# Set-up order on the Scalar and Vector engines: absolute weight sum, FFN sign weights, and entry into the first image

A Trainium2 kernel in raw Bass, reviewed for correctness before it was run.

## The reference

~~~python
import numpy as np
import jax
import jax.numpy as jnp
def _softmax(x, axis=-1):
    return jax.nn.softmax(x, axis=axis)
def _gelu(x):
    return jax.nn.gelu(x, approximate=True)
def _silu(x):
    return jax.nn.silu(x)
def _sigmoid(x):
    return jax.nn.sigmoid(x)
def _layernorm(x, axis=-1, eps=1e-05):
    m = jnp.mean(x, axis=axis, keepdims=True)
    v = jnp.var(x, axis=axis, keepdims=True)
    return (x - m) / jnp.sqrt(v + eps)
def _scatter_add(tgt, idx, src, axis=0):
    return tgt.at[idx].add(src)
def _segment_sum(src, seg, n):
    return jax.ops.segment_sum(src, seg, n)
kernel_name = 'mk_conv_attn_hybrid_d2_conv_nchw512_r2_f0da52'
def setup_inputs(seed: int=0):
    np.random.seed(seed)
    _w = jnp.asarray
    def _rec_inputs():
        import jax
        import jax.numpy as jnp
        _gk = jax.random.key(seed)
        x = 7.22e-05 + 1 * jax.random.normal(jax.random.fold_in(_gk, 1), (16, 256, 32, 32), jnp.float32)
        return x
    x = _rec_inputs()
    def _L0_conv_setup():
        import jax, jax.numpy as jnp
        import numpy as np
        GROUPS = 8
        EPS = 1e-05
        def group_norm(x, w, b, groups=GROUPS, eps=EPS):
            B, C, H, W = x.shape
            xg = x.reshape(B, groups, C // groups, H, W)
            mean = xg.mean(axis=(2, 3, 4), keepdims=True)
            var = xg.var(axis=(2, 3, 4), keepdims=True)
            xg = (xg - mean) * jax.lax.rsqrt(var + eps)
            x = xg.reshape(B, C, H, W)
            return x * w[None, :, None, None] + b[None, :, None, None]
        key = jax.random.key(seed)
        ks = jax.random.split(key, 7)
        C = 256
        x = jax.random.normal(ks[0], (16, C, 32, 32), dtype=jnp.float32)
        norm_w = jnp.ones((C,), dtype=jnp.float32)
        norm_b = jnp.zeros((C,), dtype=jnp.float32)
        s = 1.0 / np.sqrt(C)
        qkv_w = jax.random.uniform(ks[1], (3 * C, C), jnp.float32, -s, s)
        qkv_b = jax.random.uniform(ks[2], (3 * C,), jnp.float32, -s, s)
        proj_w = jax.random.uniform(ks[3], (C, C), jnp.float32, -s, s)
        proj_b = jax.random.uniform(ks[4], (C,), jnp.float32, -s, s)
        return {'x': x, 'norm_w': norm_w, 'norm_b': norm_b, 'qkv_w': qkv_w, 'qkv_b': qkv_b, 'proj_w': proj_w, 'proj_b': proj_b}
    _L0_conv_all = _L0_conv_setup()
    _L0_conv_in = {k: v for k, v in _L0_conv_all.items() if k in ('norm_w', 'norm_b', 'qkv_w', 'qkv_b', 'proj_w', 'proj_b')}
    del _L0_conv_all
    def _L1_attn_setup():
        import jax, jax.numpy as jnp
        import numpy as np
        EPS = 1e-12
        key = jax.random.key(seed)
        x = jax.random.normal(key, (8, 1024, 256), dtype=jnp.float32)
        return {'x': x}
    _L1_attn_all = _L1_attn_setup()
    _L1_attn_in = {k: v for k, v in _L1_attn_all.items() if k in ()}
    del _L1_attn_all
    def _L1_ffn_setup():
        import jax, jax.numpy as jnp
        import numpy as np
        IN_FEATURES = 256
        FEATURES = 256
        BATCH, SEQ = (8, 4096)
        def _ste(x_orig, y_proc):
            return x_orig + jax.lax.stop_gradient(y_proc - x_orig)
        key = jax.random.key(seed)
        kx, kw = jax.random.split(key)
        x = jax.random.normal(kx, (BATCH, SEQ, IN_FEATURES), dtype=jnp.float32)
        weight = jax.random.normal(kw, (IN_FEATURES, FEATURES), dtype=jnp.float32) / np.sqrt(IN_FEATURES)
        bias = jnp.zeros((FEATURES,), dtype=jnp.float32)
        return {'x': x, 'weight': weight, 'bias': bias}
    _L1_ffn_all = _L1_ffn_setup()
    _L1_ffn_in = {k: v for k, v in _L1_ffn_all.items() if k in ('weight', 'bias')}
    del _L1_ffn_all
    return {'x': x, 'L0_conv_norm_w': _L0_conv_in['norm_w'], 'L0_conv_norm_b': _L0_conv_in['norm_b'], 'L0_conv_qkv_w': _L0_conv_in['qkv_w'], 'L0_conv_qkv_b': _L0_conv_in['qkv_b'], 'L0_conv_proj_w': _L0_conv_in['proj_w'], 'L0_conv_proj_b': _L0_conv_in['proj_b'], 'L1_ffn_weight': _L1_ffn_in['weight'], 'L1_ffn_bias': _L1_ffn_in['bias']}
def reference(x, L0_conv_norm_w, L0_conv_norm_b, L0_conv_qkv_w, L0_conv_qkv_b, L0_conv_proj_w, L0_conv_proj_b, L1_ffn_weight, L1_ffn_bias):
    import jax
    import jax.numpy as jnp
    def _L0_conv_ref(x, norm_w, norm_b, qkv_w, qkv_b, proj_w, proj_b):
        import jax, jax.numpy as jnp
        import numpy as np
        GROUPS = 8
        EPS = 1e-05
        def group_norm(x, w, b, groups=GROUPS, eps=EPS):
            B, C, H, W = x.shape
            xg = x.reshape(B, groups, C // groups, H, W)
            mean = xg.mean(axis=(2, 3, 4), keepdims=True)
            var = xg.var(axis=(2, 3, 4), keepdims=True)
            xg = (xg - mean) * jax.lax.rsqrt(var + eps)
            x = xg.reshape(B, C, H, W)
            return x * w[None, :, None, None] + b[None, :, None, None]
        B, C, H, W = x.shape
        h_in = x
        xn = group_norm(x, norm_w, norm_b)
        qkv = jnp.einsum('oc,bchw->bohw', qkv_w, xn) + qkv_b[None, :, None, None]
        q, k, v = jnp.split(qkv, 3, axis=1)
        q = q.reshape(B, C, H * W)
        k = k.reshape(B, C, H * W)
        v = v.reshape(B, C, H * W)
        attn = jnp.einsum('bci,bcj->bij', q, k) / jnp.sqrt(jnp.asarray(C, x.dtype))
        attn = jax.nn.softmax(attn, axis=-1)
        out = jnp.einsum('bij,bcj->bci', attn, v).reshape(B, C, H, W)
        out = jnp.einsum('oc,bchw->bohw', proj_w, out) + proj_b[None, :, None, None]
        return h_in + out
    def _L1_attn_ref(x):
        import jax, jax.numpy as jnp
        import numpy as np
        EPS = 1e-12
        xn = x / (jnp.linalg.norm(x, axis=-1, keepdims=True) + EPS)
        scores = jnp.einsum('bid,bjd->bij', xn, xn)
        scores = scores * scores
        weights = jax.nn.softmax(scores, axis=-1)
        context = jnp.einsum('bij,bjd->bid', weights, x)
        return context
    def _L1_ffn_ref(x, weight, bias):
        import jax, jax.numpy as jnp
        import numpy as np
        IN_FEATURES = 256
        FEATURES = 256
        BATCH, SEQ = (8, 4096)
        def _ste(x_orig, y_proc):
            return x_orig + jax.lax.stop_gradient(y_proc - x_orig)
        weight_centered = weight - jnp.mean(weight)
        weight_bin = jnp.sign(weight_centered)
        weight_bin_ste = _ste(weight, weight_bin)
        scale_gamma = jnp.mean(jnp.abs(weight))
        effective_weight = weight_bin_ste * scale_gamma
        y = jnp.dot(x, effective_weight) + bias
        act_clipped = jnp.clip(y, -1.0, 1.0)
        quant_dequant = jnp.round(act_clipped * 7.0) / 7.0
        return _ste(y, quant_dequant)
    def _gn(v, G=32, eps=1e-05):
        B_, C_, H_, W_ = v.shape
        g = v.reshape(B_, G, C_ // G, H_, W_)
        m = jnp.mean(g, axis=(2, 3, 4), keepdims=True)
        s = jnp.var(g, axis=(2, 3, 4), keepdims=True)
        return ((g - m) / jnp.sqrt(s + eps)).reshape(v.shape)
    def _ln_c(v, eps=1e-06):
        m = jnp.mean(v, axis=1, keepdims=True)
        s = jnp.var(v, axis=1, keepdims=True)
        return (v - m) / jnp.sqrt(s + eps)
    def _ln_t(v, eps=1e-05):
        m = jnp.mean(v, axis=-1, keepdims=True)
        s = jnp.var(v, axis=-1, keepdims=True)
        return (v - m) / jnp.sqrt(s + eps)
    def _to_tokens(v):
        B_, C_, H_, W_ = v.shape
        return v.reshape(B_, C_, H_ * W_).transpose(0, 2, 1)
    def _from_tokens(t, like):
        B_, C_, H_, W_ = like.shape
        return t.transpose(0, 2, 1).reshape(B_, C_, H_, W_)
    x = _L0_conv_ref(x, L0_conv_norm_w, L0_conv_norm_b, L0_conv_qkv_w, L0_conv_qkv_b, L0_conv_proj_w, L0_conv_proj_b)
    t = _to_tokens(x)
    t = t + _L1_attn_ref(_ln_t(t))
    t = t + _L1_ffn_ref(_ln_t(t), L1_ffn_weight, L1_ffn_bias)
    x = _from_tokens(t, x)
    return x
_drawn_inputs = setup_inputs
def setup_inputs(seed=0):
    import zlib
    import numpy as np
    out = dict(_drawn_inputs(seed))
    spreads = {'L0_conv_norm_w': (1.0, 0.6), 'L0_conv_norm_b': (0.0, 0.1), 'L1_ffn_bias': (0.0, 0.1)}
    factors = {}
    for name, (base, spread) in spreads.items():
        noise = np.random.default_rng([zlib.crc32(name.encode()), seed]).standard_normal(out[name].shape)
        drawn = base * np.exp(spread * noise) if base else spread * noise
        out[name] = jnp.asarray(drawn.astype(out[name].dtype))
    for name, factor in factors.items():
        out[name] = (out[name] * factor).astype(out[name].dtype)
    return out
~~~

## The kernel before

This version passed the check below.

Parts that the change does not touch are left out, as marked.

~~~python
from contextlib import ExitStack
import concourse.bass as bass
from concourse import mybir
F32 = mybir.dt.float32
F32R = mybir.dt.float32r
ALU = mybir.AluOpType
ACT = mybir.ActivationFunctionType
AX = mybir.AxisListType
P = 128
BANK = 512
GROUPS = 8
GN_EPS = 1e-5
LN_EPS = 1e-5
NORM_EPS = 1e-12
LEVELS = 7.0
ROUND = 1.5 * 2.0 ** 23
def build(nc, x, norm_w, norm_b, qkv_w, qkv_b, proj_w, proj_b, ffn_w, ffn_b, out):
    B, C, H, W = x.shape
    N = H * W
    KC = C // P
    NT = N // P
    HALF = N // 2
    HT = NT // 2
    DEEP = 4
    PARTS = [(J, 0, (J + 1) * P) for J in range(NT - 1)] + [(NT - 1, 0, HALF), (NT - 1, HALF, N)]
    NP = len(PARTS)
# ... lines 27 to 30 left out
    with ExitStack() as ctx:
        def sb(name, shape, dt=F32):
            return ctx.enter_context(nc.sbuf_tensor(name, shape, dt))
        def ps(name, shape):
            return ctx.enter_context(nc.psum_tensor(name, shape, F32))
        def sem(name):
            return ctx.enter_context(nc.semaphore(name))
# ... lines 38 to 56 left out
        qkv_b_c = sb("qkv_b_c", [P, 3 * KC])
        w_sum = sb("w_sum", [P, 2])
        w_mean = sb("w_mean", [P, 2])
        x_raw = sb("x_raw", [P, KC, N])
# ... lines 61 to 113 left out
        proj_ld = ln2[:, 0:KC, :]
        ffn_ld = ln2[:, KC:2 * KC, :]
        above = ln2[:, 2 * KC:3 * KC, :]
        below = ln2[:, 3 * KC:4 * KC, :]
        projT = expo[:, 0, 0:KC * C].rearrange("p (t c) -> p t c", c=C)
        bv_wide = expo[:, 1, 0:KC * P].rearrange("p (t c) -> p t c", c=P)
        abs_w = x_tok[:, 0:KC, :]
        wide = [ps("wide0", [P, N]), ps("wide1", [P, N])]
        turn = ps("turn", [P, N])
        narrow = [ps("narrow0", [P, BANK]), ps("narrow1", [P, BANK])]
        out1 = [narrow[0]] * (NT - 2) + [wide[0][:, BANK:N], wide[1][:, BANK:N]]
        out2 = [narrow[0], narrow[1], wide[0][:, 0:BANK], wide[1][:, 0:BANK]]
        qkv_loaded = sem("qkv_loaded")
        norm_loaded = sem("norm_loaded")
        ffn_loaded = sem("ffn_loaded")
        consts_made = sem("consts_made")
        prep_pe = sem("prep_pe")
        prep_act = sem("prep_act")
        prep_dve = sem("prep_dve")
        x_loaded = [sem("x_loaded0"), sem("x_loaded1")]
        gn_stats_made = sem("gn_stats_made")
# ... lines 135 to 202 left out
        QKV_LOADS, NORM_LOADS, FFN_LOADS = 16 * 3, 16 * 2, 16 * 3
        block = ctx.enter_context(nc.Block())
        y_wide = [[wide[hf][:, m * HALF:(m + 1) * HALF] for m in range(KC)] for hf in range(2)]
        PLACES = dict(ln2T=[turn, turn], y=y_wide, tT=[turn, turn])
        LAST = dict(ln2T=[turn, wide[1]], y=[y_wide[0], [narrow[0][:, :], narrow[1][:, :]]], tT=[turn, wide[1]])
# ... lines 208 to 211 left out
        def turned(J):
            first = J % 2 * BANK if J <= HT else 0
            return turn[:, first:first + J * P]
        @block.sync
        def _(sp):
# ... lines 217 to 223 left out
            with nc.allow_non_contiguous_dma("columns of biases, once"):
# ... lines 225 to 228 left out
                sp.dma_start(norm_b_c[:, :], norm_b.rearrange("(k p) -> p k", p=P)).then_inc(norm_loaded, 16)
                sp.dma_start(ffn_ld, ffn_w.rearrange("(t p) c -> p t c", p=P)).then_inc(ffn_loaded, 16)
                sp.dma_start(ffn_b_c[:, :], ffn_b.rearrange("(k p) -> p k", p=P)).then_inc(ffn_loaded, 16)
                sp.dma_start(out_bias[:, :], proj_b.rearrange("(a c) -> a c", a=1).broadcast_to([P, C])
                             ).then_inc(ffn_loaded, 16)
            def reload(b):
                sp.wait_ge(xT_up, 2 * b)
# ... lines 236 to 248 left out
        def _(pe):
            def three(parts, outs, first=True, last=True):
# ... lines 251 to 253 left out
                return mm
            def prepare():
                pe.wait_ge(qkv_loaded, QKV_LOADS)
                for j in range(KC):
                    for i in range(KC):
                        mm = pe.transpose(turn[:, j * C + i * P:j * C + (i + 1) * P],
                                          proj_ld[:, i, tile(j)], ident[:, :])
                mm.then_inc(prep_pe, 1)
                for k in range(KC):
                    for o in range(KC):
# ... lines 264 to 266 left out
                for k in range(KC):
                    for o in range(KC):
                        mm = pe.matmul(narrow[1][:, k:k + 1], qkv_ld[:, KC + o, tile(k)], qkv_b_c[:, o:o + 1],
                                       start=o == 0, stop=o == KC - 1)
                mm.then_inc(prep_pe, 1)
                pe.wait_ge(prep_act, 1)
                for k in range(KC):
                    for o in range(KC):
                        mm = pe.matmul(wide[1][:, k * C:(k + 1) * C], qkv_ld[:, 2 * KC + o, tile(k)], projT[:, o, :],
                                       start=o == 0, stop=o == KC - 1)
                mm.then_inc(prep_pe, 1)
                pe.wait_ge(prep_dve, 2)
                for o in range(KC):
                    mm = pe.matmul(narrow[0][:, 0:C], bv_wide[:, o, :], projT[:, o, :],
                                   start=o == 0, stop=o == KC - 1)
                mm.then_inc(prep_pe, 1)
                pe.wait_ge(prep_dve, 3)
                pe.wait_ge(prep_act, 2)
                pe.wait_ge(prep_dve, 4)
                pe.matmul(narrow[1][:, 8:10], ones[:, :], w_sum[:, :], start=True, stop=True).then_inc(prep_pe, 1)
            def group_means(b):
                pe.wait_ge(gn_rows, 2 * b + 2)
# ... lines 289 to 294 left out
            def x_by_tokens(b, g):
                if g:
                    pe.wait_ge(xT_made, 2 * b + 1)
                for t in range(HT):
                    for k in range(KC):
                        mm = pe.transpose(turn[:, t * C + k * P:t * C + (k + 1) * P],
                                          x_raw[:, k, tile(HT * g + t)], ident[:, :])
                mm.then_inc(xT_up, 1)
# ... lines 303 to 344 left out
            def turn_e1(b, n):
# ... lines 346 to 348 left out
                for j in range(NT):
                    mm = pe.transpose(turn[:, tile(j)], expo[:, n % DEEP, tile(j)], ident[:, :])
                mm.then_inc(eT_up, 1)
            def product1(b, n):
# ... lines 353 to 422 left out
            def ffn(f, hf, places=PLACES):
                pe.wait_ge(ln2T_made, 2 * f + hf + 1)
                for m in range(KC):
                    for k in range(KC):
                        for part in (tokT_lo, tokT_hi):
                            mm = pe.matmul(places["y"][hf][m], sign_w[:, k, tile(m)],
                                           part[:, k, hf * HALF:(hf + 1) * HALF],
                                           start=k == 0 and part is tokT_lo, stop=k == KC - 1 and part is tokT_hi)
                mm.then_inc(y_up, 1)
            def turn_t(f, hf, places=PLACES):
# ... lines 433 to 437 left out
            def front(b, f, more):
                for k in range(KC):
                    pe.wait_ge(x_loaded[k], 16 * b + 16)
                if f is not None:
                    pe.wait_ge(pT_made, (NT - 1) * f + NT - 1)
                x_by_tokens(b, 0)
                if f is not None:
                    pe.wait_ge(t2_made, NT * f + NT - 1)
                queries(b, 0)
                x_by_tokens(b, 1)
                if f is not None:
                    pe.wait_ge(t2_made, NT * f + NT)
                else:
                    pe.wait_ge(prep_dve, 8)
                queries(b, 1)
                if f is not None:
                    pe.wait_ge(xT_made, 2 * b + 2)
                    turn_ln2(f, 0)
                else:
                    pe.wait_ge(prep_dve, 11)
                values(b, 0)
                values(b, 1)
                if f is not None:
                    pe.wait_ge(a_made, 2 * b + 1)
                    ffn(f, 0)
                    turn_ln2(f, 1)
                values(b, 2)
                values(b, 3)
                if f is not None:
                    pe.wait_ge(a_made, 2 * b + 2)
                    ffn(f, 1)
                    turn_t(f, 0)
                    pe.wait_ge(y_made, 4 * f + 2)
                scores1(b, 0)
                if f is not None:
                    pe.wait_ge(out_made, 2 * f + 1)
                    turn_t(f, 1)
                    pe.wait_ge(y_made, 4 * f + 4)
                scores1(b, 1)
                if f is not None:
                    pe.wait_ge(out_made, 2 * f + 2)
                else:
                    pe.wait_ge(xT_made, 2 * b + 2)
                turn_e1(b, 0)
                for s in range(1, NT + 1):
                    if s + 1 < NT:
                        scores1(b, s + 1)
                    if more and s == 3:
                        group_vars(b + 1)
                    if s < NT:
                        turn_e1(b, s)
                    else:
                        scores2(b, 0)
                        scores2(b, 1)
                    product1(b, s - 1)
                    if more and s == 2:
                        group_means(b + 1)
                    if more and s == 3:
                        pe.wait_ge(gn_var, b + 2)
                    if s >= 3:
                        turn_cos(b, s - 3)
                for u in range(2, NP):
                    J = PARTS[u][0]
                    if J in (5, 6):
                        turn_cos(b, J + 1)
                    scores2(b, u)
                    if 2 <= J < NT - 1:
                        turn_e2(b, J - 1)
                turn_e2(b, NT - 2)
            def back(b):
                product2(b, 0)
                turn_e2(b, NT - 1)
                for n in range(1, NT):
                    product2(b, n)
            pe.wait_ge(consts_made, 3)
            group_means(0)
            group_vars(0)
            prepare()
            pe.wait_ge(prep_dve, 6)
            front(0, None, True)
            with pe.Fori(1, B - 1) as b:
                back(b - 1)
                front(b, b - 1, True)
            back(B - 2)
            front(B - 1, B - 2, False)
            f = B - 1
            product2(f, 0)
            turn_e2(f, NT - 1)
            for n in range(1, NT - 2):
                product2(f, n)
            pe.wait_ge(pT_made, (NT - 1) * B)
            turn_ln2(f, 0, LAST)
            product2(f, NT - 2)
            product2(f, NT - 1)
            pe.wait_ge(t2_made, NT * f + NT - 1)
            ffn(f, 0, LAST)
            turn_t(f, 0, LAST)
            turn_ln2(f, 1, LAST)
            ffn(f, 1, LAST)
            turn_t(f, 1, LAST)
        @block.scalar
        def _(act):
            def prepare():
                act.wait_ge(prep_pe, 1)
                act.activation(projT, turn[:, 0:KC * C].rearrange("p (t c) -> p t c", c=C), ACT.Copy
                               ).then_inc(prep_act, 1)
                act.wait_ge(ffn_loaded, FFN_LOADS)
                act.activation(abs_w, ffn_ld, ACT.Abs, accum_out=w_sum[:, 1:2]).then_inc(prep_act, 1)
            def normalise(b, k, again):
                act.wait_ge(gn_scale, b + 1)
                if again and k == 0:
                    act.wait_ge(xn_lo_made, KC * b)
                act.activation(x_norm[:, k], x_raw[:, k], ACT.Identity, bias=gn_b[:, k:k + 1],
                               scale=gn_a[:, k:k + 1]).then_inc(xn_made, 1)
            def norm_hi(b, k, again):
                act.wait_ge(xn_made, KC * b + k + 1)
                if again:
                    act.wait_ge(s1_up, NT * b)
                act.activation(xn_hi[:, k], x_norm[:, k], ACT.Copy).then_inc(xn_hi_made, 1)
            def query_hi(b, m):
                act.wait_ge(a_up, 2 * b + m + 1)
                act.activation(a_hi[:, m], wide[m][:, :], ACT.Identity, bias=a_bias[:, m:m + 1]
                               ).then_inc(a_hi_made, 1)
            def value_hi(b, p):
                act.wait_ge(v_up, 4 * b + p + 1)
                act.activation(v[:, 2 * p:2 * p + 2, 0:C],
                               narrow[p % 2][:, :].rearrange("p (t c) -> p t c", t=2), ACT.Copy
                               ).then_inc(v_hi_made, 1)
            def exp1(b, n):
                act.wait_ge(max_made, NT * b + n + 1)
                if n >= DEEP:
                    act.wait_ge(eT_up, NT * b + n - DEEP + 1)
                act.activation(expo[:, n % DEEP], wide[n % 2][:, :], ACT.Exp, bias=neg_max[:, n:n + 1],
                               accum_out=row_sum1[:, n:n + 1]).then_inc(e1_made, 1)
            def e1T_hi(b, n):
                act.wait_ge(eT_up, NT * b + n + 1)
                if n >= 2:
                    act.wait_ge(pv1_up, NT * b + n - 1)
                act.activation(eT_hi[:, n % 2], turn[:, :], ACT.Copy).then_inc(eT_hi_made, 1)
            def layer_norm1(b, n):
                i, r = NT * b + n, n % 2
                act.wait_ge(ln1_scale, i + 1)
                if n >= 2:
                    act.wait_ge(val_made, i - 1)
                act.activation(ln_x[:, r], tok[:, n], ACT.Identity, bias=ln_shift[:, n:n + 1],
                               scale=ln_r[:, n:n + 1]).then_inc(ln1_made, 1)
                act.wait_ge(ln1_made, i + 1)
                act.activation(val[:, n, 0:C], ln_x[:, r], ACT.Copy).then_inc(val_hi_made, 1)
            def layer_norm2(b, n):
                i, r = NT * b + n, n % 2
                act.wait_ge(ln2_scale, i + 1)
                act.activation(ln2[:, n], tok[:, n], ACT.Identity, bias=ln2_shift[:, n:n + 1],
                               scale=ln2_r[:, n:n + 1]).then_inc(ln2_made, 1)
            def cosT_hi(b, n):
                act.wait_ge(cosT_up, NT * b + n + 1)
                act.activation(tokT_hi[:, :, tile(n)], narrow[1][:, 0:C].rearrange("p (k t) -> p k t", k=KC),
                               ACT.Copy).then_inc(cosT_hi_made, 1)
            def exp2(b, u):
                J, c0, c1 = PARTS[u]
                act.wait_ge(s2_up, NP * b + u + 1)
                if J >= DEEP:
                    act.wait_ge(p_made, (NT - 1) * b + J - DEEP + 1)
                if J > DEEP:
                    act.wait_ge(pT_up, (NT - 1) * b + J - DEEP)
                e = expo[:, J % DEEP, c0:c1]
                act.activation(e, wide[J % 2][:, offset(J) + c0:offset(J) + c1], ACT.Square).then_inc(sq2_made, 1)
                act.wait_ge(sq2_made, NP * b + u + 1)
                act.activation(e, e, ACT.Exp).then_inc(e2_made, 1)
            def ln2T_hi(f, hf, places=PLACES):
                act.wait_ge(ln2T_up, 2 * f + hf + 1)
                act.activation(tokT_hi[:, :, hf * HALF:(hf + 1) * HALF],
                               places["ln2T"][hf][:, :].rearrange("p (k t) -> p k t", k=KC), ACT.Copy
                               ).then_inc(ln2T_hi_made, 1)
            def ffn_out(f, hf, reuse, places=PLACES):
                act.wait_ge(y_up, 2 * f + hf + 1)
                if reuse:
                    act.wait_ge(stored[hf], 16 * f)
                for m in range(KC):
                    act.activation(y_sb[:, hf, m], places["y"][hf][m], ACT.Identity,
                                   bias=ffn_b_c[:, m:m + 1], scale=w_mean[:, 1:2]).then_inc(y_made, 1)
            def front(b, f, more, reuse=True):
                query_hi(b, 0)
                query_hi(b, 1)
                if f is not None:
                    ln2T_hi(f, 0)
                value_hi(b, 0)
                value_hi(b, 1)
                if f is not None:
                    ln2T_hi(f, 1)
                    ffn_out(f, 0, reuse)
                value_hi(b, 2)
                value_hi(b, 3)
                if f is not None:
                    ffn_out(f, 1, reuse)
                exp1(b, 0)
                e1T_hi(b, 0)
                exp1(b, 1)
                for s in range(1, NT + 1):
                    if s >= 4:
                        cosT_hi(b, s - 4)
                    if s < NT:
                        e1T_hi(b, s)
                    if s + 1 < NT:
                        exp1(b, s + 1)
                    if s >= 2:
                        layer_norm1(b, s - 2)
                    if more and s in (4, 5):
                        normalise(b + 1, s - 4, again=True)
                    if s == NT - 1:
                        exp2(b, 0)
                        exp2(b, 1)
                cosT_hi(b, 5)
                for u in range(2, NP):
                    J = PARTS[u][0]
                    if J in (4, 6):
                        cosT_hi(b, J // 2 + 4)
                    exp2(b, u)
                    if J == 3:
                        layer_norm1(b, NT - 1)
            def back(b, more):
                if more:
                    for k in range(KC):
                        norm_hi(b + 1, k, again=True)
                for n in range(NT):
                    layer_norm2(b, n)
            prepare()
            for k in range(KC):
                normalise(0, k, False)
                norm_hi(0, k, False)
            act.wait_ge(prep_dve, 11)
            front(0, None, True)
            back(0, True)
            front(1, 0, True, reuse=False)
            with act.Fori(2, B - 1) as b:
                back(b - 1, True)
                front(b, b - 1, True)
            back(B - 2, True)
            front(B - 1, B - 2, False)
            f = B - 1
            for n in range(NT - 3):
                layer_norm2(f, n)
            ln2T_hi(f, 0, LAST)
            for n in range(NT - 3, NT):
                layer_norm2(f, n)
            ffn_out(f, 0, True, LAST)
            ln2T_hi(f, 1, LAST)
            ffn_out(f, 1, True, LAST)
        @block.vector
        def _(dve):
            def aside(semaphore, value):
                dve.wait_ge(semaphore, value)
                dve.memset(carrier[:, :], 0.0)
            def first_norm_lo(k):
                dve.wait_ge(xn_hi_made, k + 1)
                dve.tensor_sub(xn_lo[:, k], x_norm[:, k], xn_hi[:, k].bitcast(F32)).then_inc(xn_lo_made, 1)
            def prepare():
                dve.wait_ge(consts_made, 3)
                dve.tensor_copy(val[:, :, C:C + 2], ones[:, 0:2 * NT].rearrange("p (t c) -> p t c", c=2)
                                ).then_inc(prep_dve, 1)
                dve.wait_ge(qkv_loaded, QKV_LOADS)
                for o in range(KC):
                    last = dve.tensor_scalar(bv_wide[:, o, :], ones[:, :], qkv_b_c[:, 2 * KC + o:2 * KC + o + 1],
                                             None, ALU.mult)
                last.then_inc(prep_dve, 1)
                dve.wait_ge(ffn_loaded, FFN_LOADS)
                dve.tensor_reduce(w_sum[:, 0:1], ffn_ld, AX.XY, ALU.add).then_inc(prep_dve, 1)
                first_norm_lo(0)
                dve.wait_ge(prep_pe, 2)
                dve.tensor_scalar(a_bias[:, :], narrow[1][:, 0:KC], scale, None, ALU.mult).then_inc(prep_dve, 1)
                g = wide[0][:, 0:KC * C].rearrange("p (k c) -> p k c", k=KC)
                dve.tensor_scalar(qk_hi[:, :, :], g, scale, None, ALU.mult).then_inc(prep_dve, 1)
                dve.wait_ge(prep_dve, 5)
                dve.scalar_tensor_tensor(qk_lo[:, :, :], g, scale, qk_hi[:, :, :].bitcast(F32),
                                         ALU.mult, ALU.subtract).then_inc(prep_dve, 1)
                first_norm_lo(1)
                dve.wait_ge(prep_pe, 3)
                g = wide[1][:, 0:KC * C].rearrange("p (k c) -> p k c", k=KC)
                dve.tensor_copy(pv_hi[:, :, :], g).then_inc(prep_dve, 1)
                dve.wait_ge(prep_dve, 7)
                dve.tensor_sub(pv_lo[:, :, :], g, pv_hi[:, :, :].bitcast(F32)).then_inc(prep_dve, 1)
                dve.wait_ge(prep_pe, 4)
                dve.tensor_tensor(out_bias[:, :], narrow[0][:, 0:C], out_bias[:, :], ALU.add)
                dve.wait_ge(prep_pe, 5)
                dve.tensor_scalar(w_mean[:, :], narrow[1][:, 8:10], 1.0 / (C * C), None, ALU.mult
                                  ).then_inc(prep_dve, 1)
                dve.wait_ge(prep_dve, 9)
                dve.tensor_scalar(above, ffn_ld, w_mean[:, 0:1], None, ALU.is_gt)
                dve.tensor_scalar(below, ffn_ld, w_mean[:, 0:1], None, ALU.is_lt).then_inc(prep_dve, 1)
                dve.wait_ge(prep_dve, 10)
                dve.tensor_tensor(sign_w[:, :, :], above, below, ALU.subtract).then_inc(prep_dve, 1)
            def gn_sums(b, k):
                dve.wait_ge(x_loaded[k], 16 * b + 16)
                for s in range(2):
                    dve.bn_stats(gn_stats[:, k, s, :], x_raw[:, k, s * BANK:(s + 1) * BANK]).then_inc(gn_stats_made, 1)
                aside(gn_stats_made, 4 * b + 2 * k + 2)
                dve.bn_aggr(gn_mv[:, k, :], gn_stats[:, k, :, :]).then_inc(gn_rows, 1)
            def gn_deviation(b):
                dve.wait_ge(gn_mean_up, b + 1)
                dve.tensor_copy(gn_m[:, :], narrow[1][:, 0:KC]).then_inc(gn_steps, 1)
                dve.wait_ge(gn_steps, 3 * b + 1)
                dve.tensor_sub(gn_d[:, :], gn_mv[:, :, 0], gn_m[:, :]).then_inc(gn_steps, 1)
                dve.wait_ge(gn_steps, 3 * b + 2)
                dve.tensor_mul(gn_e[:, :], gn_d[:, :], gn_d[:, :]).then_inc(gn_steps, 1)
                dve.wait_ge(gn_steps, 3 * b + 3)
                dve.tensor_add(gn_e[:, :], gn_e[:, :], gn_mv[:, :, 1]).then_inc(gn_dev, 1)
            def gn_variance(b):
                dve.wait_ge(gn_var_up, b + 1)
                dve.tensor_scalar(gn_v[:, :], narrow[1][:, 0:KC], GN_EPS, None, ALU.add).then_inc(gn_var, 1)
            def x_tokens(b, g):
                dve.wait_ge(xT_up, 2 * b + g + 1)
                dve.tensor_tensor(x_tok[:, HT * g:HT * (g + 1), :],
                                  turn[:, :].rearrange("p (t c) -> p t c", t=HT),
                                  out_bias[:, :].unsqueeze(1).broadcast_to([P, HT, C]), ALU.add).then_inc(xT_made, 1)
            def query_lo(b, m):
                dve.wait_ge(a_hi_made, 2 * b + m + 1)
                dve.scalar_tensor_tensor(a_lo[:, m], wide[m][:, :], a_bias[:, m:m + 1], a_hi[:, m].bitcast(F32),
                                         ALU.add, ALU.subtract).then_inc(a_made, 1)
            def value_lo(b, p):
                dve.wait_ge(v_hi_made, 4 * b + p + 1)
                dve.tensor_sub(v[:, 2 * p:2 * p + 2, C:2 * C], narrow[p % 2][:, :].rearrange("p (t c) -> p t c", t=2),
                               v[:, 2 * p:2 * p + 2, 0:C].bitcast(F32)).then_inc(v_made, 1)
            def row_max(b, n):
                dve.wait_ge(s1_up, NT * b + n + 1)
                dve.tensor_reduce(neg_max[:, n:n + 1], wide[n % 2][:, :], AX.X, ALU.max, negate=True
                                  ).then_inc(max_made, 1)
            def e1T_lo(b, n):
                dve.wait_ge(eT_hi_made, NT * b + n + 1)
                dve.tensor_sub(eT_lo[:, n % 2], turn[:, :], eT_hi[:, n % 2].bitcast(F32)).then_inc(eT_made, 1)
            def residual1(b, n):
                i = NT * b + n
                dve.wait_ge(pv1_up, i + 1)
                dve.reciprocal(inv_sum1[:, n:n + 1], row_sum1[:, n:n + 1]).then_inc(t1_steps, 1)
                dve.wait_ge(t1_steps, i + 1)
                dve.scalar_tensor_tensor(tok[:, n], out1[n][:, 0:C], inv_sum1[:, n:n + 1], x_tok[:, n],
                                         ALU.mult, ALU.add).then_inc(t1_made, 1)
                dve.wait_ge(t1_made, i + 1)
                dve.bn_stats(ln_stats[:, n, :], tok[:, n]).then_inc(ln1_stats_made, 1)
                aside(ln1_stats_made, i + 1)
                dve.bn_aggr(ln_mv[:, n, :], ln_stats[:, n, :]).then_inc(ln1_mv_made, 1)
            def cosT_lo(b, n):
                dve.wait_ge(cosT_hi_made, NT * b + n + 1)
                dve.tensor_sub(tokT_lo[:, :, tile(n)], narrow[1][:, 0:C].rearrange("p (k t) -> p k t", k=KC),
                               tokT_hi[:, :, tile(n)].bitcast(F32)).then_inc(cosT_made, 1)
            def e2_hi(b, u):
                J, c0, c1 = PARTS[u]
                dve.wait_ge(e2_made, NP * b + u + 1)
                dve.tensor_copy(prob[:, 0, J, c0:c1], expo[:, J % DEEP, c0:c1]).then_inc(p_hi_made, 1)
            def e2_last_lo(b, u):
                J, c0, c1 = PARTS[u]
                dve.wait_ge(p_hi_made, NP * b + u + 1)
                dve.tensor_sub(prob[:, 1, J, c0:c1], expo[:, J % DEEP, c0:c1],
                               prob[:, 0, J, c0:c1].bitcast(F32)).then_inc(p_last_made, 1)
            def e2T_parts(b, J):
                up = turned(J).rearrange("p (i t) -> p i t", i=J)
                dve.wait_ge(pT_up, (NT - 1) * b + J)
                dve.tensor_copy(prob[:, 0, 0:J, tile(J)], up).then_inc(pT_hi_made, 1)
                dve.wait_ge(pT_hi_made, (NT - 1) * b + J)
                dve.tensor_sub(prob[:, 1, 0:J, tile(J)], up, prob[:, 0, 0:J, tile(J)].bitcast(F32)
                               ).then_inc(pT_made, 1)
            def residual2(b, n):
                i = NT * b + n
                dve.wait_ge(pv2_up, i + 1)
                dve.reciprocal(inv_sum2[:, n:n + 1], out2[n % 4][:, C:C + 1]).then_inc(t2_steps, 1)
                dve.wait_ge(t2_steps, i + 1)
                dve.scalar_tensor_tensor(tok[:, n], out2[n % 4][:, 0:C], inv_sum2[:, n:n + 1], tok[:, n],
                                         ALU.mult, ALU.add).then_inc(t2_made, 1)
                dve.wait_ge(t2_made, i + 1)
                dve.bn_stats(ln2_stats[:, n, :], tok[:, n]).then_inc(ln2_stats_made, 1)
                aside(ln2_stats_made, i + 1)
                dve.bn_aggr(ln2_mv[:, n, :], ln2_stats[:, n, :]).then_inc(ln2_mv_made, 1)
            def ln2T_lo(f, hf, places=PLACES):
                dve.wait_ge(ln2T_hi_made, 2 * f + hf + 1)
                s = slice(hf * HALF, (hf + 1) * HALF)
                dve.tensor_sub(tokT_lo[:, :, s], places["ln2T"][hf][:, :].rearrange("p (k t) -> p k t", k=KC),
                               tokT_hi[:, :, s].bitcast(F32)).then_inc(ln2T_made, 1)
            def clip(f, hf):
                dve.wait_ge(y_made, 4 * f + 2 * hf + 2)
                dve.tensor_scalar(y_sb[:, hf], y_sb[:, hf], 1.0, -1.0, ALU.min, ALU.max).then_inc(clip_made, 1)
            def quantise(f, hf):
                i = 2 * f + hf
                dve.wait_ge(clip_made, i + 1)
                dve.tensor_scalar(y_sb[:, hf], y_sb[:, hf], LEVELS, ROUND, ALU.mult, ALU.add).then_inc(q_steps, 1)
                dve.wait_ge(q_steps, i + 1)
                dve.tensor_scalar(y_sb[:, hf], y_sb[:, hf], -ROUND, 1.0 / LEVELS, ALU.add, ALU.mult
                                  ).then_inc(q_made, 1)
            def output(f, hf, places=PLACES):
                dve.wait_ge(tT_up, 2 * f + hf + 1)
                dve.wait_ge(q_made, 2 * f + hf + 1)
                dve.tensor_tensor(y_sb[:, hf], places["tT"][hf][:, :].rearrange("p (k t) -> p k t", k=KC), y_sb[:, hf],
                                  ALU.add).then_inc(out_made, 1)
            def front(b, f, more):
                x_tokens(b, 0)
                x_tokens(b, 1)
                query_lo(b, 0)
                if f is not None:
                    ln2T_lo(f, 0)
                query_lo(b, 1)
                value_lo(b, 0)
                value_lo(b, 1)
                if f is not None:
                    ln2T_lo(f, 1)
                    clip(f, 0)
                value_lo(b, 2)
                value_lo(b, 3)
                if f is not None:
                    clip(f, 1)
                    output(f, 0)
                row_max(b, 0)
                if f is not None:
                    output(f, 1)
                row_max(b, 1)
                e1T_lo(b, 0)
                if more:
                    gn_sums(b + 1, 0)
                for s in range(1, NT + 1):
                    if more and s == 3:
                        gn_deviation(b + 1)
                    if s >= 2:
                        residual1(b, s - 2)
                    if s + 1 < NT:
                        row_max(b, s + 1)
                    if more and s == 3:
                        gn_variance(b + 1)
                    if s >= 4:
                        cosT_lo(b, s - 4)
                    if s < NT:
                        e1T_lo(b, s)
                    if more and s == 1:
                        gn_sums(b + 1, 1)
                residual1(b, NT - 1)
                cosT_lo(b, 5)
                for u in range(NP):
                    J = PARTS[u][0]
                    if J == 6:
                        cosT_lo(b, 7)
                    if 2 <= J < NT - 1:
                        e2T_parts(b, J - 1)
                    if J == 4:
                        cosT_lo(b, 6)
                    if u == NP - 1:
                        e2T_parts(b, NT - 2)
                    e2_hi(b, u)
                    if J == NT - 1:
                        e2_last_lo(b, u)
            def back(b):
                e2T_parts(b, NT - 1)
                for n in range(NT):
                    residual2(b, n)
            for k in range(KC):
                gn_sums(0, k)
            gn_deviation(0)
            gn_variance(0)
            prepare()
            front(0, None, True)
            with dve.Fori(1, B - 1) as b:
                back(b - 1)
                front(b, b - 1, True)
            back(B - 2)
            front(B - 1, B - 2, False)
            f = B - 1
            e2T_parts(f, NT - 1)
            for n in range(NT - 2):
                residual2(f, n)
            ln2T_lo(f, 0, LAST)
            for n in range(NT - 2, NT):
                residual2(f, n)
            clip(f, 0)
# ... lines 905 to 911 left out
        def _(pool):
            def prepare():
                pool.memset(ones[:, :], 1.0)
                pool.memset(minus_half[:, :], -0.5)
# ... lines 916 to 998 left out
            def front(b, f, more):
                if f is not None:
                    quantise(f, 0)
                    quantise(f, 1)
# ... lines 1003 to 1019 left out
            def back(b, more):
# ... lines 1021 to 1023 left out
                for n in range(NT):
                    layer_norm2(b, n)
            prepare()
            pool.wait_ge(norm_loaded, NORM_LOADS)
            gn_coefficients(0)
            front(0, None, True)
            with pool.Fori(1, B - 1) as b:
                back(b - 1, True)
# ... lines 1032 to 1035 left out
_INS = ['x', 'L0_conv_norm_w', 'L0_conv_norm_b', 'L0_conv_qkv_w', 'L0_conv_qkv_b', 'L0_conv_proj_w',
        'L0_conv_proj_b', 'L1_ffn_weight', 'L1_ffn_bias']
def kernel(**inputs):
# ... lines 1039 to 1044 left out
    for name in _INS:
        a = np.ascontiguousarray(inputs[name])
        arrays[f"in_{name}"] = a
        args.append(nc.dram_tensor(f"in_{name}", a.shape, mb.dt.from_np(a.dtype), kind="ExternalInput").ap())
    shape = arrays["in_x"].shape
    out = nc.dram_tensor("out", shape, mb.dt.from_np(np.dtype("float32")), kind="ExternalOutput").ap()
# ... lines 1051 to 1053 left out
~~~

## The change

The change shortens the path from kernel start to the first image's attention. The Scalar engine normalises the first image before it forms the absolute sum of the FFN weight, and it enters `front(0, ...)` once `a_bias` exists (`prep_dve` 4) instead of after the whole Vector set-up. The Vector engine takes the mean and sign of the FFN weight out of `prepare()` into `signs()`. It runs `signs()` after the first half of `x_tokens`, so that the Tensor engine can go on to the second half while the signs are made.

~~~diff
--- before.py
+++ after.py
@@ -536,14 +536,8 @@
             ffn(f, 1, LAST)
             turn_t(f, 1, LAST)
         @block.scalar
         def _(act):
-            def prepare():
-                act.wait_ge(prep_pe, 1)
-                act.activation(projT, turn[:, 0:KC * C].rearrange("p (t c) -> p t c", c=C), ACT.Copy
-                               ).then_inc(prep_act, 1)
-                act.wait_ge(ffn_loaded, FFN_LOADS)
-                act.activation(abs_w, ffn_ld, ACT.Abs, accum_out=w_sum[:, 1:2]).then_inc(prep_act, 1)
             def normalise(b, k, again):
                 act.wait_ge(gn_scale, b + 1)
                 if again and k == 0:
                     act.wait_ge(xn_lo_made, KC * b)
@@ -659,13 +653,17 @@
                     for k in range(KC):
                         norm_hi(b + 1, k, again=True)
                 for n in range(NT):
                     layer_norm2(b, n)
-            prepare()
+            act.wait_ge(prep_pe, 1)
+            act.activation(projT, turn[:, 0:KC * C].rearrange("p (t c) -> p t c", c=C), ACT.Copy
+                           ).then_inc(prep_act, 1)
             for k in range(KC):
                 normalise(0, k, False)
                 norm_hi(0, k, False)
-            act.wait_ge(prep_dve, 11)
+            act.wait_ge(ffn_loaded, FFN_LOADS)
+            act.activation(abs_w, ffn_ld, ACT.Abs, accum_out=w_sum[:, 1:2]).then_inc(prep_act, 1)
+            act.wait_ge(prep_dve, 4)
             front(0, None, True)
             back(0, True)
             front(1, 0, True, reuse=False)
             with act.Fori(2, B - 1) as b:
@@ -716,8 +714,9 @@
                 dve.wait_ge(prep_dve, 7)
                 dve.tensor_sub(pv_lo[:, :, :], g, pv_hi[:, :, :].bitcast(F32)).then_inc(prep_dve, 1)
                 dve.wait_ge(prep_pe, 4)
                 dve.tensor_tensor(out_bias[:, :], narrow[0][:, 0:C], out_bias[:, :], ALU.add)
+            def signs():
                 dve.wait_ge(prep_pe, 5)
                 dve.tensor_scalar(w_mean[:, :], narrow[1][:, 8:10], 1.0 / (C * C), None, ALU.mult
                                   ).then_inc(prep_dve, 1)
                 dve.wait_ge(prep_dve, 9)
@@ -826,8 +825,10 @@
                 dve.tensor_tensor(y_sb[:, hf], places["tT"][hf][:, :].rearrange("p (k t) -> p k t", k=KC), y_sb[:, hf],
                                   ALU.add).then_inc(out_made, 1)
             def front(b, f, more):
                 x_tokens(b, 0)
+                if f is None:
+                    signs()
                 x_tokens(b, 1)
                 query_lo(b, 0)
                 if f is not None:
                     ln2T_lo(f, 0)
~~~

## The check

The check is the build for the chip, then a run in the instruction-level simulator with its race detector on. The run must end, and the outputs must be finite and agree with the reference within bounds. The ways it can end:

A. it passes
B. a data race: two accesses to the same memory (SBUF, PSUM or DRAM) that nothing orders, a PSUM bank conflict among them
C. a semaphore race: a wait that different increments can meet, or an increment or clear that is not ordered with a wait and can change what the wait sees
D. deadlock or hang: instructions wait on each other for ever, whether the build finds the cycle, the simulator stops, or the run times out
E. NaN or inf turns up in an output or on the way
F. wrong values: finite, but they differ from the reference by more than the check allows
G. a read of memory that was never written or still holds another tile's data, or an access out of bounds
H. the build refuses the kernel: no space, an operand or instruction that the hardware rules do not allow, or a check of the builder such as low-precision accumulation
I. the chip stops the program with an error

## The review, before the run

**Semaphore counts.** `prep_dve` still rises in one order on one engine: `val` 1, `bv_wide` 2, `w_sum` 3, `a_bias` 4, `qk_hi` 5, `qk_lo` 6, `pv_hi` 7, `pv_lo` 8, then in `signs()` 9, 10, 11. `prep_act` is still `projT` 1, abs 2. No value changes meaning, and each of these two semaphores has one incrementing engine.

**Deadlock.** PE waits for `prep_act` 2 before its fifth `prep_pe`. The abs now follows `normalise` and `norm_hi`, which need `gn_scale`. That comes from the statistics DVE finishes before `prepare()`, and from `group_means(0)` and `group_vars(0)`, which PE issues before its own. DVE's `x_tokens(0, 0)` needs `xT_up` 1, which PE reaches after `prep_dve` 6. PE's second half needs `xT_made` 1, given before `signs()`. `values` waits for `prep_dve` 11, and `signs()` needs only `prep_pe` 5, already issued. No cycle.

**`abs_w` over `x_tok`.** ACT writes `x_tok[:, 0:KC, :]` and DVE's `x_tokens(0, 0)` overwrites it. The chain is abs, `prep_act` 2, PE's wait in `prepare`, `x_by_tokens`, `xT_up`, DVE's wait. Ordered.

**Weaker ACT wait (11 to 4).** `query_hi` reads `a_bias`, which is increment 4. `w_mean` is first read by ACT in `ffn_out(0, ...)` behind `y_up`, and PE has passed `prep_dve` 11 by then. `exp1` overwrites `projT` and `bv_wide` only after PE's later score matmuls. `layer_norm2` overwrites `ffn_ld`, `above` and `below` only after the second-residual chain, which DVE issues after `signs()`. Safe.

**PSUM.** `signs()` reads `narrow[1][:, 8:10]`, and PE does not write `narrow` again before `prep_dve` 11. `out_bias` reads `narrow[0]` under the same guard. `turn` is rewritten only after `prep_act` 1, then `xT_made` 1. `wide[0]` and `wide[1]` are guarded by `prep_dve` 6 and 8.

**`out_bias`, the place that deserves the least trust.** DVE writes it in the last line of `prepare()`:

`dve.tensor_tensor(out_bias[:, :], narrow[0][:, 0:C], out_bias[:, :], ALU.add)`

This instruction has no `then_inc`. Before the change, the next instructions were `w_mean` with increment 9 and then `dve.wait_ge(prep_dve, 9)`. In-order completion on DVE made that wait cover `out_bias` too, well before `x_tokens`.

After the change, the next DVE compute instruction is `x_tokens(0, 0)`, which reads all of `out_bias` through `broadcast_to([P, HT, C])`. Only `dve.wait_ge(xT_up, 1)` stands between them.

That semaphore comes from PE, so the question is what PE had seen of DVE. Before `xT_up` 1, PE waits for `prep_dve` 2, 3, 4 and 6. All of these precede the `out_bias` write, and so do 7 and 8. The first increment after the write is 9, now behind `x_tokens(0, 0)`. No path leads from completion of the write to the start of the read.

The Trainium skill's VectorE page says the drain between DVE instructions does not make a same-engine read after write safe, and that a semaphore between them removes the stale read. The kernel follows this everywhere else: `qk_hi` to `qk_lo` waits for 5, `pv_hi` to `pv_lo` for 7, `reciprocal` to its use for `t1_steps`, and `bn_stats` to `bn_aggr` goes through `aside`.

In time, the PE transposes probably leave DVE long enough to finish, so the numbers would likely be right. A detector that follows semaphores would still report the pair. `x_tokens(0, 1)` is covered, since `signs()` waits for 9.

**Numerics, shapes, initialisation.** Arithmetic, shapes and dtypes are unchanged. `out_bias` is loaded under `ffn_loaded`, which DVE waited for earlier.

Chances: A 14%, B 79%, C 2%, D 2%, E 0.5%, F 1%, G 0.5%, H 0.5%, I 0.5%.

Forecast: B

## The result

The version failed with a data race.

~~~text
RaceCondition: Single-core race (core 0)
READ(out_bias) without proper synchronization with prior op WRITE(out_bias) which is DVE instruction #25, but this READ is only synchronized with DVE instructions through #23.
Prior Instruction I-3990 : DVE TensorTensor wait:S[prep_pe]>=4 out=[dt.float32@out_bias_set:[[256, 128], [1, 256]]] in=[dt.float32@narrow0_set:[[512, 128], [1, 256]], dt.float32@out_bias_set:[[256, 128], [1, 256]]] op=AluOpType.add 
Current Instruction I-3992 : DVE TensorTensor wait:S[xT_up]>=1 out=[dt.float32@x_tok_set:[[2048, 128], [1, 1024]]] in=[dt.float32@turn_set:[[1024, 128], [1, 1024]], dt.float32@out_bias_set:[[256, 128], [0, 4], [1, 256]]] op=AluOpType.add  update:S[xT_made]++1
~~~

## The repair

A later version passed the same check. Against the failing version:

~~~diff
--- before.py
+++ after.py
@@ -448,19 +448,19 @@
                 if f is not None:
                     pe.wait_ge(t2_made, NT * f + NT)
                 else:
                     pe.wait_ge(prep_dve, 8)
                 queries(b, 1)
                 if f is not None:
                     pe.wait_ge(xT_made, 2 * b + 2)
                     turn_ln2(f, 0)
                 else:
-                    pe.wait_ge(prep_dve, 11)
+                    pe.wait_ge(prep_dve, 12)
                 values(b, 0)
                 values(b, 1)
                 if f is not None:
                     pe.wait_ge(a_made, 2 * b + 1)
                     ffn(f, 0)
                     turn_ln2(f, 1)
                 values(b, 2)
                 values(b, 3)
                 if f is not None:
@@ -708,27 +708,28 @@
                 dve.scalar_tensor_tensor(qk_lo[:, :, :], g, scale, qk_hi[:, :, :].bitcast(F32),
                                          ALU.mult, ALU.subtract).then_inc(prep_dve, 1)
                 first_norm_lo(1)
                 dve.wait_ge(prep_pe, 3)
                 g = wide[1][:, 0:KC * C].rearrange("p (k c) -> p k c", k=KC)
                 dve.tensor_copy(pv_hi[:, :, :], g).then_inc(prep_dve, 1)
                 dve.wait_ge(prep_dve, 7)
                 dve.tensor_sub(pv_lo[:, :, :], g, pv_hi[:, :, :].bitcast(F32)).then_inc(prep_dve, 1)
                 dve.wait_ge(prep_pe, 4)
-                dve.tensor_tensor(out_bias[:, :], narrow[0][:, 0:C], out_bias[:, :], ALU.add)
+                dve.tensor_tensor(out_bias[:, :], narrow[0][:, 0:C], out_bias[:, :], ALU.add
+                                  ).then_inc(prep_dve, 1)
             def signs():
                 dve.wait_ge(prep_pe, 5)
                 dve.tensor_scalar(w_mean[:, :], narrow[1][:, 8:10], 1.0 / (C * C), None, ALU.mult
                                   ).then_inc(prep_dve, 1)
-                dve.wait_ge(prep_dve, 9)
+                dve.wait_ge(prep_dve, 10)
                 dve.tensor_scalar(above, ffn_ld, w_mean[:, 0:1], None, ALU.is_gt)
                 dve.tensor_scalar(below, ffn_ld, w_mean[:, 0:1], None, ALU.is_lt).then_inc(prep_dve, 1)
-                dve.wait_ge(prep_dve, 10)
+                dve.wait_ge(prep_dve, 11)
                 dve.tensor_tensor(sign_w[:, :, :], above, below, ALU.subtract).then_inc(prep_dve, 1)
             def gn_sums(b, k):
                 dve.wait_ge(x_loaded[k], 16 * b + 16)
                 for s in range(2):
                     dve.bn_stats(gn_stats[:, k, s, :], x_raw[:, k, s * BANK:(s + 1) * BANK]).then_inc(gn_stats_made, 1)
                 aside(gn_stats_made, 4 * b + 2 * k + 2)
                 dve.bn_aggr(gn_mv[:, k, :], gn_stats[:, k, :, :]).then_inc(gn_rows, 1)
             def gn_deviation(b):
                 dve.wait_ge(gn_mean_up, b + 1)
@@ -819,18 +820,20 @@
                 dve.wait_ge(q_steps, i + 1)
                 dve.tensor_scalar(y_sb[:, hf], y_sb[:, hf], -ROUND, 1.0 / LEVELS, ALU.add, ALU.mult
                                   ).then_inc(q_made, 1)
             def output(f, hf, places=PLACES):
                 dve.wait_ge(tT_up, 2 * f + hf + 1)
                 dve.wait_ge(q_made, 2 * f + hf + 1)
                 dve.tensor_tensor(y_sb[:, hf], places["tT"][hf][:, :].rearrange("p (k t) -> p k t", k=KC), y_sb[:, hf],
                                   ALU.add).then_inc(out_made, 1)
             def front(b, f, more):
+                if f is None:
+                    dve.wait_ge(prep_dve, 9)
                 x_tokens(b, 0)
                 if f is None:
                     signs()
                 x_tokens(b, 1)
                 query_lo(b, 0)
                 if f is not None:
                     ln2T_lo(f, 0)
                 query_lo(b, 1)
                 value_lo(b, 0)
~~~

## Which parts matter

Each of these was run through the same check:

- the repair without its part at lines 457 to 457 (from `pe.wait_ge(prep_dve, 11)`) of the failing version: passed the check
- only the part of the repair at lines 828 to 828 (from `x_tokens(b, 0)`) of the failing version: deadlocked ("DeadlockException: Deadlock detected! / simulate(): machine quiescent with 42 timeline(s) still parked — deadlock: /   core 0 I-178: parked on DeviceAcquire { device: Engine { engine: PE, component: WAIT_STAGE }, role: OTHER, parts: DeviceParts { mask: 65535, mode: 0 } }")
- the repair without its part at lines 717 to 717 (from `dve.tensor_tensor(out_bias[:, :], narrow[0][:, 0:C], out_bias[:, :], A`) of the failing version: deadlocked ("DeadlockException: Deadlock detected! / simulate(): machine quiescent with 42 timeline(s) still parked — deadlock: /   core 0 I-178: parked on DeviceAcquire { device: Engine { engine: PE, component: WAIT_STAGE }, role: OTHER, parts: DeviceParts { mask: 65535, mode: 0 } }")
- the repair without its part at lines 722 to 725 (from `dve.wait_ge(prep_dve, 9)`) of the failing version: failed with a data race ("RaceCondition: Single-core race (core 0) / READ(w_mean) without proper synchronization with prior op WRITE(w_mean) which is DVE instruction #27, but this READ is only synchronized with DVE instructions through #25. / Prior Instruction I-3995 : DVE TensorScalarPtr wait:S[prep_pe]>=5 out=[dt.float32@w_mean_set:[[2, 128], [1, 2]]] in=[dt.float32@narrow1_set+8:[[512, 128], [1, 2]], 0.0000152587890625] op0=AluOpType.mult reverse0=False op1=AluOpType.bypass reverse1=False apply_transpose=False is_tensor_scalar_addr=False is_scalar_tensor_tensor=False is_tensor")
- only the part of the repair at lines 457 to 457 (from `pe.wait_ge(prep_dve, 11)`) of the failing version: failed with a data race, as before
- only the part of the repair at lines 717 to 717 (from `dve.tensor_tensor(out_bias[:, :], narrow[0][:, 0:C], out_bias[:, :], A`) of the failing version: failed with a data race, as before

## Why

**The fault.** The change splits `signs()` off from `prepare()`. The last instruction left in `prepare()` is

`dve.tensor_tensor(out_bias[:, :], narrow[0][:, 0:C], out_bias[:, :], ALU.add)`

and it has no `then_inc`. The first `prep_dve` increment after it, 9, is on the `w_mean` instruction. Before the change, DVE waited for that 9 inside `prepare()`, ahead of `x_tokens(0, 0)`. After it, `front` calls `x_tokens(b, 0)` first and `signs()` second, so the wait that covered `out_bias` follows its first reader.

**The message, counted.** With KC = 2, the DVE compute instructions up to the write are:

- `gn_sums` twice, 4 each, the `memset` in `aside` included: #1 to #8
- `gn_deviation`: #9 to #12; `gn_variance`: #13
- `val` #14, `bv_wide` #15 and #16, `w_sum` #17, `first_norm_lo(0)` #18
- `a_bias` #19, `qk_hi` #20, `qk_lo` #21, `first_norm_lo(1)` #22
- `pv_hi` #23, `pv_lo` #24, `out_bias` #25

This agrees with "DVE instruction #25". The bound "through #23" is DVE's own `dve.wait_ge(prep_dve, 7)`, met by `pv_hi`. The reader's wait, `xT_up` at 1, adds nothing: the last DVE increment PE waited for before it is `prep_dve` 6, which is #21.

**What removes it.** Three parts work together.

- Line 717 puts `.then_inc(prep_dve, 1)` on the `out_bias` write, making it increment 9.
- Line 828 adds `dve.wait_ge(prep_dve, 9)` before `x_tokens(b, 0)` when `f is None`. The read now waits for completion of the write.
- Lines 722 to 725 renumber the waits in `signs()`, because `w_mean` is now 10 and `below` is 11.

This is a cure: the missing order between write and read now exists. The full repair without line 457 passed, so these three parts are enough.

The part runs agree.

- Line 717 alone signals, but nothing waits for that increment before `x_tokens(0, 0)` reads: the same race.
- Line 828 alone deadlocks. In DVE's code order its wait for 9 comes first. The instruction that would make 9, `w_mean`, comes later in the same stream, after `x_tokens(0, 0)`. Only 8 increments precede the wait, so DVE waits for an instruction behind itself.
- The repair without line 717 deadlocks in the same way.
- The repair without lines 722 to 725 leaves `wait_ge(prep_dve, 9)` after `w_mean`. The `out_bias` increment now meets it. With `x_tokens(0, 0)` as #26, `w_mean` is #27, and its read is covered only through #25, as that message says.
- The full repair without line 828 was not run. The `out_bias` race should remain, since that is what line 717 alone shows.

**What has nothing to do with it.** Line 457 raises PE's wait from 11 to 12. The repair without it passed, and with it alone the race remained. It keeps the old meaning, that all of the set-up is done. With 11 under the new numbering, `w_mean` has already read `narrow[1]`. PE's first use of `sign_w` in `ffn` lies behind `ln2T_made`, which a later DVE instruction increments. The Scalar-engine reordering and its wait for `prep_dve` 4 are untouched by the repair and passed with it.

**Not settled.** Which PE instruction I-178 is in the deadlock messages is not shown. The first wait in the printed PE code that could not then be met is `pe.wait_ge(xT_made, 2 * b + 1)`.

## On a chip

It could do harm, but no run shows it: the Trainium skill's VectorE page reports stale reads measured on trn2 when one Vector instruction reads what the one before it wrote with no semaphore between, and nothing in the code makes `xT_up` arrive after the `out_bias` write has finished. The measured cases were a `[P,1]` scalar and the tail of a tile, whereas `x_tokens` reads `out_bias` from its first column, so whether stale bias values would appear here is open.

## The review in hindsight

The review named the right letter, the right pair of instructions and the right reason. The deciding step was to ask which increment first follows the `out_bias` write, and where DVE waits for it: "The first increment after the write is 9, now behind `x_tokens(0, 0)`." Listing PE's waits before `xT_up` (2, 3, 4 and 6) then closed the route through PE.

One statement had little under it: "In time, the PE transposes probably leave DVE long enough to finish". It leans on the write starting soon after `prep_pe` 4 arrives. In the code, DVE reaches that wait only after `first_norm_lo(1)`, `pv_hi` and `pv_lo`. Of DVE's set-up, PE needs nothing past `prep_dve` 6 to start `x_by_tokens(0, 0)`, and all three come after 6. PE may therefore raise `xT_up` before DVE has even issued the `out_bias` write, and the two DVE instructions would then run back to back. The forecast did not depend on this.

## What to carry to other kernels

When instructions are moved out of a set-up routine, list every instruction left behind that has no increment of its own, and find which later increment and wait used to cover it. If that wait now comes after the first reader, the order is gone unless another wait or an explicit drain supplies it, even when both instructions are on DVE. When an increment is added to a counted semaphore, recheck every wait for a count at or past the new one: a wait left too low admitted a new race here, and a wait without its increment deadlocked.
